# A change to a kernel

A Trainium2 kernel in raw Bass. Each change is traced through the code before it is run; then its result is given, and at the end why.

## The inputs

From the reference program:

~~~python
kernel_name = 'mk_vit_tower_d1_tok_img768_r4_ab8a28'
~~~

The reference program's inputs, by name, type and shape:

~~~text
x: float32 [64, 3, 128, 128]
L0_tok_patch_w: float32 [192, 3, 16, 16]
L0_tok_patch_b: float32 [192]
L0_tok_ln_g: float32 [192]
L0_tok_ln_b: float32 [192]
L0_tok_qkv_w: float32 [192, 576]
L0_tok_qkv_b: float32 [576]
L0_tok_proj_w: float32 [192, 192]
L0_tok_proj_b: float32 [192]
L0_tok_ff1_w: float32 [192, 768]
L0_tok_ff1_b: float32 [768]
L0_tok_ff2_w: float32 [768, 192]
L0_tok_ff2_b: float32 [192]
L0_attn_in_proj_weight: float32 [576, 192]
L0_attn_in_proj_bias: float32 [576]
L0_attn_logit_scale: float32 [12, 1, 1]
L0_attn_head_scale: float32 [12, 1, 1]
L0_attn_out_w: float32 [192, 192]
L0_attn_out_b: float32 [192]
L0_ffn_wq: float32 [192, 192]
L0_ffn_bq: float32 [192]
L0_ffn_wk: float32 [192, 192]
L0_ffn_bk: float32 [192]
L0_ffn_wv: float32 [192, 192]
L0_ffn_bv: float32 [192]
L0_ffn_wo: float32 [192, 192]
L0_ffn_bo: float32 [192]
L0_ffn_ln1_g: float32 [192]
L0_ffn_ln1_b: float32 [192]
L0_ffn_ln2_g: float32 [192]
L0_ffn_ln2_b: float32 [192]
L0_ffn_fc1_w: float32 [768, 192]
L0_ffn_fc1_b: float32 [768]
L0_ffn_fc2_w: float32 [192, 768]
L0_ffn_fc2_b: float32 [192]
L0_ffn_r_ln_g: float32 [192]
L0_ffn_r_ln_b: float32 [192]
L0_ffn_r_in_w: float32 [128, 192]
L0_ffn_r_in_b: float32 [128]
L0_ffn_r_o1_w: float32 [128, 256]
L0_ffn_r_o1_b: float32 [128]
L0_ffn_r_o2_w: float32 [64, 128]
L0_ffn_r_o2_b: float32 [64]
L0_ffn_r_o3_w: float32 [4, 64]
L0_ffn_r_o3_b: float32 [4]
L0_ffn_lra_down: float32 [3, 64, 192]
L0_ffn_lra_up: float32 [3, 192, 64]
~~~

## The kernel

This version passes the check below. Parts that the changes do not touch are left out, as marked.

~~~python
from contextlib import ExitStack
import numpy as np
# ... lines 3 to 8 stand in the diff
AX = mybir.AxisListType.X
IMAGES, SEQ, DIM, HEADS, MLP = 64, 64, 192, 12, 768
PATCH, CHANNELS = 16, 3
FEATS = CHANNELS * PATCH * PATCH
P = 128
HALF = DIM // 2
HD = DIM // HEADS
HH = HEADS // 2
TOKENS = IMAGES * SEQ
GROUP = 512
TILES = GROUP // P
GROUPS = TOKENS // GROUP
KP = FEATS // P
KM = MLP // P
PART = 256
PARTS = TOKENS // PART
UNITS = 2 * TOKENS // P
UPP = 2 * PART // P
UPG = 8
RHD, RH2, BITS = 128, 64, 2
RANK3 = 192
ROW = DIM + 8
# ... lines 31 to 36 stand in the diff
        body(i, lambda lag, i=i: 0 <= i - lag < turns)
    with engine.Fori(lags + 1, turns) as i:
        body(i, lambda lag: True)
    for i in range(turns, turns + lags):
        body(i, lambda lag, i=i: 0 <= i - lag < turns)
def sweep_pairs(engine, turns, lags, body):
# ... lines 43 to 49 left out
def wait(engine, sem, value):
    if isinstance(value, int) and value <= 0:
        return
    engine.wait_ge(sem, value)
def waits(engine, *pairs):
    values = [v for _, v in pairs]
    for v in values:
        if not isinstance(v, int):
            engine.compute_val(v)
    for (sem, _), value in zip(pairs, values):
        wait(engine, sem, value)
class Memory:
    def __init__(self, nc, ctx, phase):
        self.nc, self.ctx, self.phase, self.held = nc, ctx, phase, []
        ctx.callback(self.clear)
# ... lines 65 to 72 stand in the diff
        self.held.append(self.nc.alloc_semaphore(f"{self.phase}_{name}"))
        return self.held[-1]
    def sems(self, name, n):
        return [self.sem(f"{name}{i}") for i in range(n)]
def load_weights(nc, mem, w, ins):
    done = {k: mem.sem(f"loaded_{k}") for k in ("patch", "ff", "tok", "cos", "ffn")}
    counts = dict.fromkeys(done, 0)
    plan = {k: [] for k in done}
    def take(which, dst, src):
        plan[which].append((dst, src))
        counts[which] += 16
    def chunked(which, name, key, rows, chunks, cols, bias=None):
        w[name] = mem.sb(name, [rows + (bias is not None), chunks, cols])
# ... lines 86 to 91 left out
    def spread(which, name, key, cols):
        w[name] = mem.sb(name, [P, cols])
        take(which, w[name][:, :], ins[key].rearrange("(a n) -> a n", a=1).to_broadcast([P, cols]))
    def plain(which, name, key, rows, cols):
        w[name] = mem.sb(name, [rows, cols])
# ... lines 97 to 103 left out
    chunked("ff", "ff1", "tok_ff1_w", HALF, 2, MLP, "tok_ff1_b")
    chunked("ff", "ff2", "tok_ff2_w", P, KM, DIM)
    column("ff", "ff2_col", "tok_ff2_b", HALF, 2)
    spread("ff", "ff2_b", "tok_ff2_b", DIM)
# ... lines 108 to 114 left out
    chunked("ffn", "r_in_raw", "r_in_w", HALF, 2, RHD)
    chunked("ffn", "ffn_qkv_raw", "ffn_qkv_w", HALF, 2, 3 * DIM)
    chunked("ffn", "fc1_raw", "fc1_w", HALF, 2, MLP)
# ... lines 118 to 120 left out
    chunked("ffn", "r_o1", "r_o1_w", RHD, 2, RHD)
    column("ffn", "r_o1_b", "ffn_r_o1_b", RHD, 1)
    plain("ffn", "r_o2", "r_o2_w", RHD, RH2)
# ... lines 124 to 131 left out
    w["fold_bias"] = mem.sb("fold_bias", [1, RHD + 3 * DIM + MLP])
    for at, key, n in ((0, "ffn_r_in_b", RHD), (RHD, "ffn_qkv_b", 3 * DIM), (RHD + 3 * DIM, "ffn_fc1_b", MLP)):
        take("ffn", w["fold_bias"][0:1, at:at + n], ins[key].rearrange("(a n) -> a n", a=1))
    w["done"], w["counts"], w["plan"] = done, counts, plan
def start_loads(engine, w, which):
    for dst, src in w["plan"][which]:
        engine.dma_start(dst, src).then_inc(w["done"][which], 16)
def layer(pe, out, lhs, rhs):
# ... lines 140 to 145 stand in the diff
    return slice(n * size, (n + 1) * size)
def patch_phase(nc, w, patches, x1_dram, y_dram):
    with ExitStack() as ctx:
        mem = Memory(nc, ctx, "patch")
        raw = mem.sb("raw", [P, 2, KP, GROUP])
        xr = mem.sb("xr", [P, TILES, DIM])
        stats = mem.sb("stats", [P, TILES, 6])
        mv = mem.sb("mv", [P, TILES, 2])
        vare = mem.sb("vare", [P, TILES])
        power = mem.sb("power", [P, TILES])
        rstd = mem.sb("rstd", [P, TILES])
        posb = mem.sb("posb", [P, DIM])
# ... lines 158 to 164 stand in the diff
        ps_t = [mem.ps(f"ps_t{i}") for i in range(2)]
        ps_h = [mem.ps(f"ps_h{i}") for i in range(2)]
        ps_y = [mem.ps(f"ps_y{i}") for i in range(2)]
        raw_loaded = mem.sems("raw_loaded", 2)
        const_set = mem.sem("const_set")
        posb_set = mem.sem("posb_set")
        patched = mem.sem("patched")
        evacuated = mem.sem("evacuated")
        counted = mem.sem("counted")
        measured = mem.sem("measured")
        varied = mem.sem("varied")
        rooted = mem.sem("rooted")
        normed = mem.sem("normed")
# ... lines 178 to 183 stand in the diff
        y_summed = mem.sem("y_summed")
        y_ready = mem.sem("y_ready")
        x1_stored = mem.sem("x1_stored")
        y_stored = mem.sem("y_stored")
        with nc.Block() as block:
            @block.sync
            def _(sp):
                start_loads(sp, w, "patch")
                sp.dma_start(raw[:, 0, :, :], patches[0]).then_inc(raw_loaded[0], 16)
                start_loads(sp, w, "ff")
                def turn(i, par, active):
                    if active(0) and not (isinstance(i, int) and i == 0):
                        wait(sp, patched, TILES * (i - 1))
                        sp.dma_start(raw[:, par, :, :], patches[i]).then_inc(raw_loaded[par], 16)
                    if isinstance(i, int) and i == 1:
# ... lines 199 to 207 left out
            def _(pe):
                pe.wait_ge(w["done"]["patch"], w["counts"]["patch"])
                pe.wait_ge(const_set, 2)
                def turn(i, par, active):
                    if active(1):
                        wait(pe, placed, TILES * i)
                        for c in range(2):
                            wait(pe, xt_ready, 2 * (i - 2) + c + 1 if not (isinstance(i, int) and i < 2) else 0)
                            for t in range(TILES):
                                last = pe.transpose(ps_t[c][0:HALF, span(t, P)], x1[:, t, span(c, HALF)], w["ident"][:, :])
                            last.then_inc(turned, 1)
                    if active(0):
                        wait(pe, raw_loaded[par], 16 * (i // 2 + 1) if isinstance(i, int) else 8 * (i - par) + 16)
                        for t in range(TILES):
                            wait(pe, evacuated, TILES * i + t - 1)
                            layer(pe, ps_patch[t % 2][:, 0:DIM],
                                  [raw[:, par, k, span(t, P)] for k in range(KP)],
# ... lines 225 to 235 stand in the diff
                                if m == 0:
                                    wait(pe, gelued, KM * (i - 1) + k + 1)
                                last = pe.matmul(ps_y[m][0:HALF, :], w["ff2"][:, k, span(m, HALF)], hT[:, k, :],
                                                 start=(k == 0), stop=(k == KM - 1))
                            last.then_inc(y_summed, 1)
                sweep_pairs(pe, GROUPS, 1, turn)
            @block.scalar
            def _(act):
                act.wait_ge(w["done"]["ff"], w["counts"]["ff"])
                def turn(i, par, active):
                    if active(1):
                        for k in range(KM):
                            wait(act, hidden, KM * (i - 1) + k + 1)
                            act.activation(hT[:, k, :], ps_h[k % 2][:, :], ACT.Gelu_apprx_tanh).then_inc(gelued, 1)
# ... lines 250 to 255 left out
                        for a in range(2):
                            act.dma_start(y_dram[2 * (i - 1) + a], yT[:, :, span(a, PART)]).then_inc(y_stored, 16)
                sweep_pairs(act, GROUPS, 1, turn)
            @block.gpsimd
            def _(pool):
                pool.memset(power[:, :], -0.5).then_inc(const_set, 1)
                pool.wait_ge(w["done"]["patch"], w["counts"]["patch"])
                pool.tensor_tensor(posb[:, :], w["ln_b"][:, :], w["pe"][:, :], ALU.add).then_inc(posb_set, 1)
                pool.wait_ge(const_set, 2)
# ... lines 265 to 272 left out
                        wait(pool, x1_stored, 16 * i)
                        wait(pool, turned, 2 * i)
                        for t in range(TILES):
                            wait(pool, gained, TILES * i + t + 1)
                            pool.tensor_tensor(x1[:, t, :], xg[:, t, :], posb[:, :], ALU.add).then_inc(placed, 1)
# ... lines 278 to 291 stand in the diff
                            dve.tensor_tensor(xr[:, t, :], ps_patch[t % 2][:, 0:DIM], w["patch_b"][:, :], ALU.add).then_inc(evacuated, 1)
                            wait(dve, evacuated, TILES * i + t + 1)
                            dve.bn_stats(stats[:, t, :], xr[:, t, :]).then_inc(counted, 1)
                            dve.drain()
                            dve.bn_aggr(mv[:, t, :], stats[:, t, :]).then_inc(measured, 1)
                        wait(dve, measured, TILES * i + TILES)
                        dve.tensor_scalar(vare[:, :], mv[:, :, 1], EPS, None, ALU.add).then_inc(varied, 1)
                        wait(dve, rooted, i + 1)
                        wait(dve, gained, TILES * i)
# ... lines 301 to 306 stand in the diff
    qkv_w = w[{"tok": "tok_qkv", "cos": "cos_qkv", "ffn": "ffn_qkv"}[kind]]
    proj_w = w[{"tok": "tok_proj", "cos": "cos_proj", "ffn": "ffn_proj"}[kind]]
    loaded = w["done"][kind], w["counts"][kind]
    L_S, L_V, L_VCOPY = (9, 6, 8) if cos else (4, 5, 5)
    L_SUM, L_T, L_PV = L_S + 1, L_S + 3, L_S + 4
    L_PROJ = L_PV + 1
# ... lines 313 to 316 left out
    with ExitStack() as ctx:
        mem = Memory(nc, ctx, kind)
        xT = mem.sb("xT", [HALF + 1, 2, 2, PART])
# ... lines 320 to 356 left out
        const_set = mem.sem("const_set")
# ... lines 358 to 406 left out
        with nc.Block() as block:
            @block.sync
            def _(sp):
                def load(j, par):
                    wait(sp, v_mm, j - 1)
                    sp.dma_start(xT[0:HALF, par, :, :], x_src(j)).then_inc(x_loaded[par], 16)
# ... lines 413 to 419 left out
                sp.wait_ge(const_set, 5)
                def step(i, u, active):
                    lag, at = (7, 0) if cos else (0, 1)
                    j, par, _, r = part(i, u, lag)
                    if active(lag) and r == at:
                        waits(sp, (qk_ready if cos else k_ready, 2 * j + 2 if cos else j + 1), (scored, UPP * (j - 1)))
                        for h in range(HH):
                            rows = span(h, HD)
                            sp.dma_start(kmask[rows, par, :, h, :], qkT[rows, par, 2:4, :]).then_inc(kmask_loaded[par], 16)
                    if not cos:
                        j, par, _, r = part(i, u, L_PROJ + 1)
                        if active(L_PROJ + 1) and r == UPP - 1:
                            wait(sp, out_ready, 2 * (j + 1))
                            sp.dma_start(out_dram[j], outb[:, par, :, :]).then_inc(stored[par], 16)
                            if not (isinstance(j, int) and j + 2 >= PARTS):
                                load_res(j + 2, par)
                    j, par, _, r = part(i, u, L_V)
                    if active(L_V) and r == 0 and not (isinstance(j, int) and j + 2 >= PARTS):
# ... lines 438 to 443 left out
            def _(pe):
                pe.wait_ge(*loaded)
                pe.wait_ge(const_set, 5)
                def project_part(out, cols, par, into):
                    for m in range(2):
                        c0 = cols + m * HALF
                        last = layer(pe, out[0:HALF, span(m, PART)],
                                     [qkv_w[0:HALF, 0, c0:c0 + HALF], qkv_w[0:HALF + 1, 1, c0:c0 + HALF]],
                                     [xT[0:HALF, par, 0, :], xT[0:HALF + 1, par, 1, :]])
                    last.then_inc(into, 1)
                def step(i, u, active):
                    if active(L_S):
# ... lines 456 to 461 left out
                        for a in range(2):
                            cols = slice(t * P + a * SEQ, t * P + (a + 1) * SEQ)
                            last = pe.matmul(ps_s[ring][span(a, SEQ), 0:HH * SEQ], qkT[:, par, c, cols],
                                             kmask[:, par, c, :, cols], start=True, stop=True)
                        last.then_inc(scored, 1)
                    if active(L_T):
# ... lines 468 to 470 left out
                        for b in range(3):
                            last = pe.transpose(ps_pt[ring][:, span(b, P)],
                                                probs[:, (u - L_T) % 4, 2 * b:2 * b + 2, :].rearrange("p h k -> p (h k)"),
                                                w["ident"][:, :])
                        last.then_inc(turned, 1)
                    j, par, before, r = part(i, u, L_N)
                    if cos and active(L_N) and r == 0:
                        for t in range(2):
                            wait(pe, qkn_ready, 2 * j + t + 1)
                            wait(pe, qk_copied, 2 * min(j + 1, PARTS - 1) + t + 1 if isinstance(j, int) else 2 * (j + 1) + t + 1)
                            for m in range(4):
                                last = pe.transpose(ps_x[t][0:HALF, span(m, P)], qkn[:, t, span(m, HALF)], w["ident"][:, :])
                            last.then_inc(qkt, 1)
# ... lines 484 to 492 left out
                    if active(L_V) and r == 0:
                        if cos:
                            wait(pe, v_ready, j)
                        else:
                            wait(pe, k_ready, min(j + 2, PARTS) if isinstance(j, int) else j + 2)
                        for a in range(4):
                            for odd in range(2):
                                c0 = V0 + odd * HALF
                                last = layer(pe, ps_v[span(odd, SEQ), span(a, HALF)],
                                             [xT[0:HALF, par, 0, span(a, SEQ)], xT[0:HALF + 1, par, 1, span(a, SEQ)]],
                                             [qkv_w[0:HALF, 0, c0:c0 + HALF], qkv_w[0:HALF + 1, 1, c0:c0 + HALF]])
                        last.then_inc(v_mm, 1)
                    if active(L_PV):
# ... lines 506 to 512 left out
                        for a in range(2):
                            for b in range(3):
                                last = pe.matmul(ps_o[span(b, 2 * HD), c * P + a * SEQ:c * P + (a + 1) * SEQ],
                                                 vblk[:, par, 2 * t + a, 3 * c + b, :], probsT[:, ring, b, span(a, SEQ)],
                                                 start=True, stop=True)
                        last.then_inc(mixed, 1)
                    j, par, before, r = part(i, u, 0)
                    if active(0) and cos and r == 0:
                        wait(pe, x_loaded[par], 16 * (before + 1))
                        for t in range(2):
                            wait(pe, qk_ready, 2 * (j - 2) + t + 1 if not (isinstance(j, int) and j < 2) else 0)
                            wait(pe, qk_copied, 2 * (j - 1) + t + 1 if not (isinstance(j, int) and j < 1) else 0)
                            layer(pe, ps_x[t][:, 0:2 * DIM], [xT[0:HALF, par, 0, span(t, P)], xT[0:HALF + 1, par, 1, span(t, P)]],
                                  [qkv_w[0:HALF, 0, 0:2 * DIM], qkv_w[0:HALF + 1, 1, 0:2 * DIM]]).then_inc(qk_mm, 1)
                    if not cos and active(L_PROJ):
                        j, par, before, r = part(i, u, L_PROJ)
                        if r % 2:
# ... lines 530 to 532 left out
                            layer(pe, ps_r[:, 0:DIM], [oT[0:HALF, t, 0, :], oT[0:HALF + 1, t, 1, :]],
# ... lines 534 to 536 left out
            def _(act):
# ... lines 538 to 540 left out
                def step(i, u, active):
# ... lines 542 to 552 left out
                    if active(0) and cos and r == 1:
                        for t in range(2):
                            wait(act, qk_mm, 2 * j + t + 1)
                            wait(act, norm_summed, 2 * (j - 1) + t + 1 if not (isinstance(j, int) and j == 0) else 0)
                            act.activation(square[:, t, :], ps_x[t][:, 0:2 * DIM], ACT.Square).then_inc(squared, 1)
                            wait(act, qkn_ready, 2 * (j - 1) + t + 1 if not (isinstance(j, int) and j == 0) else 0)
# ... lines 559 to 578 left out
                    if cos and active(L_N) and r == 0:
                        for t in range(2):
# ... lines 581 to 584 left out
                            act.activation(qkT[0:HALF, par, :, span(t, P)],
                                           ps_x[t][0:HALF, :].rearrange("p (c t) -> p c t", c=4), ACT.Copy).then_inc(qk_ready, 1)
                    j, par, before, r = part(i, u, L_VCOPY)
                    if active(L_VCOPY) and r == 0:
                        wait(act, v_mm, j + 1)
                        wait(act, mixed, UPP * (j - 1))
                        for odd in range(2):
                            last = act.activation(vblk[span(odd, SEQ), par, :, :, span(odd, HD)],
                                                   ps_v[span(odd, SEQ), 0:4 * HALF].rearrange("p (a b d) -> p a b d", a=4, d=HD),
                                                  ACT.Copy)
                        last.then_inc(v_ready, 1)
                run(act, step)
            @block.gpsimd
            def _(pool):
                pool.memset(kmask[:, 0, :, :, :], 0.0).then_inc(const_set, 1)
                pool.memset(kmask[:, 1, :, :, :], 0.0).then_inc(const_set, 1)
# ... lines 601 to 626 left out
            def _(dve):
                dve.memset(xT[HALF:HALF + 1, :, :, :], 1.0).then_inc(const_set, 1)
                dve.memset(qkT[HALF:P, :, :, :], 0.0).then_inc(const_set, 1)
                if not cos:
                    dve.memset(oT[HALF:HALF + 1, :, :, :], 1.0)
                dve.memset(vblk[:, :, :, :, :], 0.0).then_inc(const_set, 1)
# ... lines 633 to 638 left out
                dve.wait_ge(const_set, 5)
                def step(i, u, active):
# ... lines 641 to 652 left out
                    if active(L_S):
# ... lines 654 to 659 left out
                        dve.tensor_tensor(shifted[:, ring, :, :], scores,
                                          rowmax[:, ring, :].unsqueeze(2).to_broadcast([P, HH, SEQ]), ALU.subtract).then_inc(shift_done, 1)
# ... lines 662 to 669 left out
                    if cos and active(0) and r == 1:
# ... lines 671 to 679 left out
                        dve.tensor_scalar(rnorm[:, :, :].bitcast(I32), floor2[:, :, :].bitcast(I32), -0.5, float(RSQRT_BITS),
                                          ALU.mult, ALU.add).then_inc(guessed, 1)
                    j, par, before, r = part(i, u, 4)
                    if cos and active(4) and r == 0:
# ... lines 684 to 695 left out
                        for t in range(2):
                            wait(dve, qk_copied, 2 * j + t + 1)
                            wait(dve, qkt, 2 * (j - 1) + t + 1 if not (isinstance(j, int) and j == 0) else 0)
# ... lines 699 to 705 left out
                        wait(dve, kmask_loaded[par], 16 * HH * before)
                        dve.tensor_copy(qkT[0:HALF, par, 2:4, :],
                                        ps_x[0][0:HALF, :].rearrange("p (c t) -> p c t", c=2)).then_inc(k_ready, 1)
                run(dve, step)
def mlp_phase(nc, w, x2_dram, h_dram, big):
    with ExitStack() as ctx:
# ... lines 712 to 718 stand in the diff
        mv = mem.sb("mv", [P, TILES, 2])
        vare = mem.sb("vare", [P, TILES])
        power = mem.sb("power", [P, TILES])
        rstd = mem.sb("rstd", [P, TILES])
        un = mem.sb("un", [P, TILES, DIM])
        ps_t = [mem.ps(f"ps_t{i}") for i in range(2)]
        ps_u = [mem.ps(f"ps_u{i}") for i in range(2)]
        ps_h = [mem.ps(f"ps_h{i}") for i in range(2)]
        ps_f = [mem.ps(f"ps_f{i}") for i in range(2)]
        const_set = mem.sem("const_set")
# ... lines 729 to 734 stand in the diff
        summed = mem.sem("summed")
        added = mem.sem("added")
        counted, measured = mem.sem("counted"), mem.sem("measured")
        varied, rooted = mem.sem("varied"), mem.sem("rooted")
        normed = mem.sem("normed")
        u_turned = mem.sem("u_turned")
        u_ready = mem.sem("u_ready")
        h_stored = mem.sem("h_stored")
        with nc.Block() as block:
            @block.sync
            def _(sp):
# ... lines 746 to 754 left out
            @block.tensor
            def _(pe):
                pe.wait_ge(const_set, 2)
                def turn(i, active):
                    if active(1):
# ... lines 760 to 767 stand in the diff
                            wait(pe, u_ready, 2 * (i - 3) + c + 1 if not (isinstance(i, int) and i < 3) else 0)
                            for t in range(TILES):
                                last = pe.transpose(ps_u[c][0:HALF, span(t, P)], un[:, t, span(c, HALF)], w["ident"][:, :])
                            last.then_inc(u_turned, 1)
                    if active(0):
                        wait(pe, x2_loaded, 16 * (i + 1))
                        for c in range(2):
                            wait(pe, xt_ready, 2 * (i - 1) + c + 1 if not (isinstance(i, int) and i < 1) else 0)
                            for t in range(TILES):
                                last = pe.transpose(ps_t[c][0:HALF, span(t, P)], x2[:, t, span(c, HALF)], w["ident"][:, :])
                            last.then_inc(turned, 1)
                    if active(1):
                        wait(pe, gelued, KM * i)
                        for t in range(TILES):
                            wait(pe, added, TILES * (i - 1) + t - 1)
                            layer(pe, ps_f[t % 2][:, 0:DIM], [hT[:, k, span(t, P)] for k in range(KM)],
# ... lines 784 to 786 left out
            def _(act):
                def turn(i, active):
                    if active(1):
                        for k in range(KM):
                            wait(act, hidden, KM * (i - 1) + k + 1)
                            wait(act, summed, TILES * (i - 1))
                            act.activation(hT[:, k, :], ps_h[k % 2][:, :], ACT.Gelu_apprx_tanh).then_inc(gelued, 1)
# ... lines 794 to 801 left out
            def _(pool):
                pool.memset(power[:, :], -0.5).then_inc(const_set, 1)
                pool.wait_ge(const_set, 2)
# ... lines 805 to 807 left out
                        wait(pool, added, TILES * (i - 1))
                        pool.tensor_tensor(x2b[:, :, :], x2[:, :, :],
                                           w["ff2_b"][:, :].unsqueeze(1).to_broadcast([P, TILES, DIM]), ALU.add).then_inc(biased, 1)
                        wait(pool, varied, i)
                        pool.tensor_tensor(rstd[:, :], vare[:, :], power[:, :], ALU.pow).then_inc(rooted, 1)
# ... lines 813 to 825 stand in the diff
                        for t in range(TILES):
                            n = TILES * (i - 1) + t + 1
                            wait(dve, summed, n)
                            dve.tensor_tensor(h[:, t, :], ps_f[t % 2][:, 0:DIM], x2b[:, t, :], ALU.add).then_inc(added, 1)
                            wait(dve, added, n)
# ... lines 831 to 837 left out
                        for t in range(TILES):
                            last = dve.tensor_scalar(un[:, t, :], h[:, t, :], mv[:, t, 0:1], rstd[:, t:t + 1],
                                                     ALU.subtract, ALU.mult)
                        last.then_inc(normed, 1)
                sweep(dve, GROUPS, 2, turn)
def fold_phase(nc, w):
    jobs = (("r_in", "r_ln", RHD, 0), ("ffn_qkv", "ln1", 3 * DIM, RHD), ("fc1", "ln2", MLP, RHD + 3 * DIM))
    pieces = [(name, norm, a, min(a + 512, n), at) for name, norm, n, at in jobs for a in range(0, n, 512)]
    with ExitStack() as ctx:
        mem = Memory(nc, ctx, "fold")
        bias_row = mem.sb("bias_row", [1, RHD + 3 * DIM + MLP])
# ... lines 849 to 853 left out
        with nc.Block() as block:
            @block.tensor
            def _(pe):
                pe.wait_ge(w["done"]["ffn"], w["counts"]["ffn"])
                for (name, norm, a, b, at), bank in zip(pieces, banks):
                    raw = w[name + "_raw"]
                    layer(pe, bank[0:1, 0:b - a], [w[norm + "_b"][:, c:c + 1] for c in range(2)],
                          [raw[:, c, a:b] for c in range(2)]).then_inc(shifted, 1)
            @block.vector
            def _(dve):
                dve.wait_ge(w["done"]["ffn"], w["counts"]["ffn"])
                dve.wait_ge(w["done"]["cos"], w["counts"]["cos"])
# ... lines 866 to 872 left out
                for n, (name, norm, a, b, at) in enumerate(pieces):
# ... lines 874 to 878 left out
            def _(sp):
# ... lines 880 to 883 left out
def router_phase(nc, w, big, h_dram, h4_dram, z_dram, bits_dram, zn_dram):
    with ExitStack() as ctx:
        mem = Memory(nc, ctx, "router")
        oT = mem.sb("oT", [HALF + 1, 2, GROUP])
# ... lines 888 to 900 left out
        znT = mem.sb("znT", [HALF + 1, 2, GROUP])
        eT = mem.sb("eT", [P, GROUP])
        esum = mem.sb("esum", [P, 8])
        emean = mem.sb("emean", [P, 8])
        h1 = mem.sb("h1", [P, GROUP])
        h2 = mem.sb("h2", [RH2 + 1, GROUP])
# ... lines 907 to 911 left out
        ps_t = [mem.ps(f"ps_t{i}") for i in range(2)]
        ps_e, ps_1, ps_2, ps_l = (mem.ps(f"ps_{x}") for x in "e12l")
        const_set = mem.sem("const_set")
# ... lines 915 to 935 left out
        with nc.Block() as block:
            @block.sync
            def _(sp):
                def turn(i, active):
# ... lines 940 to 947 left out
                    if active(2):
                        wait(sp, znt_ready, 2 * (i - 1))
                        for a in range(2):
                            sp.dma_start(zn_dram[2 * (i - 2) + a], znT[0:HALF, :, span(a, PART)]).then_inc(zn_stored, 16)
# ... lines 952 to 960 left out
            def _(pe):
                pe.wait_ge(const_set, 5)
                def turn(i, active):
                    if active(3):
                        wait(pe, mean_ready, i - 2)
                        wait(pe, h1_ready, i - 3)
                        layer(pe, ps_1[:, :].rearrange("p (b n) -> p b n", n=SEQ), [w["r_o1"][:, 0, :], w["r_o1"][:, 1, :]],
                              [eT[:, :].rearrange("p (b n) -> p b n", n=SEQ),
                               emean[:, :].unsqueeze(2).to_broadcast([P, 8, SEQ])]).then_inc(h1_mm, 1)
                    if active(1):
                        wait(pe, o_ready, 2 * i)
                        for t in range(TILES):
                            wait(pe, added, TILES * (i - 1) + t - 1)
                            layer(pe, ps_a[t % 2][:, 0:DIM], halves(oT, span(t, P)),
# ... lines 975 to 979 left out
                    if active(2):
                        wait(pe, zn_ready, i - 1)
                        for c in range(2):
                            wait(pe, znt_ready, 2 * (i - 3) + c + 1 if not (isinstance(i, int) and i < 3) else 0)
                            for t in range(TILES):
                                last = pe.transpose(ps_t[c][0:HALF, span(t, P)], zn[:, t, span(c, HALF)], w["ident"][:, :])
                            last.then_inc(turned, 1)
                    if active(3):
                        wait(pe, h2_ready, i - 2)
                        wait(pe, route_step, RS * (i - 3))
                        for t in range(TILES):
                            last = pe.matmul(ps_l[:, span(t, 2 * BITS)], h2[:, span(t, P)], w["r_o3"][:, :], start=True, stop=True)
                        last.then_inc(l_mm, 1)
                    if active(2):
                        wait(pe, znt_ready, 2 * (i - 1))
                        wait(pe, e_ready, i - 2)
                        layer(pe, ps_e[:, :], [w["r_in"][0:HALF, 0, :], w["r_in"][0:HALF + 1, 1, :]],
                              halves(znT, slice(0, GROUP))).then_inc(e_mm, 1)
                sweep(pe, GROUPS, 3, turn)
            @block.scalar
            def _(act):
                def turn(i, active):
# ... lines 1002 to 1015 left out
                    if active(2):
                        for c in range(2):
# ... lines 1018 to 1020 left out
                            act.activation(znT[0:HALF, c, :], ps_t[c][0:HALF, :], ACT.Copy).then_inc(znt_ready, 1)
# ... lines 1022 to 1026 left out
            def _(pool):
                pool.memset(power[:, :], -0.5).then_inc(const_set, 1)
                pool.wait_ge(const_set, 5)
# ... lines 1030 to 1037 left out
            def _(dve):
                dve.memset(oT[HALF:HALF + 1, :, :], 1.0).then_inc(const_set, 1)
                dve.memset(znT[HALF:HALF + 1, :, :], 1.0).then_inc(const_set, 1)
                dve.memset(h2[RH2:RH2 + 1, :], 1.0).then_inc(const_set, 1)
                dve.memset(route[:, :, :], 0.0).then_inc(const_set, 1)
                dve.wait_ge(const_set, 5)
                def turn(i, active):
                    if active(1):
# ... lines 1046 to 1064 left out
                        for t in range(TILES):
                            dve.tensor_scalar(z[:, t, :], h4[:, t, :], mv[:, t, 0:1], rstd[:, t:t + 1],
                                              ALU.subtract, ALU.mult).then_inc(z_ready, 1)
# ... lines 1068 to 1070 left out
                        for t in range(TILES):
                            last = dve.tensor_scalar(zn[:, t, :], z[:, t, :], rz[:, t:t + 1], None, ALU.mult)
                        last.then_inc(zn_ready, 1)
                    if active(3):
# ... lines 1075 to 1079 left out
                        pairs = logits[:, :, :].rearrange("p t (b l) -> p t b l", l=2)
                        dve.tensor_tensor(beat[:, :, :], pairs[:, :, :, 1], pairs[:, :, :, 0], ALU.is_gt).then_inc(route_step, 1)
# ... lines 1082 to 1086 left out
                        dve.tensor_tensor(route[:, :, 3], route[:, :, 1], both[:, :], ALU.subtract).then_inc(route_step, 1)
                        dve.tensor_tensor(route[:, :, 4], route[:, :, 0], both[:, :], ALU.subtract).then_inc(route_step, 1)
                        dve.scalar_tensor_tensor(beat[:, :, 0], route[:, :, 0], -1.0, route[:, :, 1], ALU.mult, ALU.subtract).then_inc(select_step, 1)
# ... lines 1090 to 1101 left out
def last_phase(nc, w, h5_dram, bits_dram, h4_dram, out_dram):
    with ExitStack() as ctx:
        mem = Memory(nc, ctx, "last")
        h5 = mem.sb("h5", [P, TILES, DIM])
        h5r = mem.sb("h5r", [P, TILES, DIM])
        bits = mem.sb("bits", [P, TILES, 8])
        h4 = mem.sb("h4", [P, TILES, DIM])
        select = mem.sb("select", [P, TILES, 8])
        stats = mem.sb("stats", [P, TILES, 6])
        mv = mem.sb("mv", [P, TILES, 2])
        vare = mem.sb("vare", [P, TILES])
# ... lines 1113 to 1119 stand in the diff
        outT = mem.sb("outT", [HALF, 2, GROUP])
        down = mem.sb("down", [P, TILES, RANK3])
        downT = mem.sb("downT", [HALF, 2, GROUP])
        base = mem.sb("base", [P, TILES, DIM])
        fin = mem.sb("fin", [P, TILES, DIM])
        ps_t = [mem.ps(f"ps_t{i}") for i in range(2)]
        ps_h = [mem.ps(f"ps_h{i}") for i in range(2)]
        ps_f = [mem.ps(f"ps_f{i}") for i in range(2)]
        ps_d = [mem.ps(f"ps_d{i}") for i in range(2)]
        const_set = mem.sem("const_set")
        h5_loaded, r_loaded, s_loaded = mem.sem("h5_loaded"), mem.sem("r_loaded"), mem.sem("s_loaded")
        counted, measured = mem.sem("counted"), mem.sem("measured")
# ... lines 1132 to 1137 stand in the diff
        biased = mem.sem("biased")
        out_ready = mem.sem("out_ready")
        o_turned, ot_ready = mem.sem("o_turned"), mem.sem("ot_ready")
        downed, down_ready = mem.sem("downed"), mem.sem("down_ready")
        d_turned, dt_ready = mem.sem("d_turned"), mem.sem("dt_ready")
        upped = mem.sem("upped")
# ... lines 1144 to 1146 left out
        with nc.Block() as block:
            @block.sync
            def _(sp):
# ... lines 1150 to 1167 left out
            def _(pe):
                pe.wait_ge(const_set, 2)
                def transposes(source, into, rows=HALF):
                    for c in range(2):
                        for t in range(TILES):
                            last = pe.transpose(ps_t[c][0:rows, span(t, P)], source[:, t, span(c, HALF)], w["ident"][:, :])
                        last.then_inc(into, 1)
                def second(i, t):
                    wait(pe, biased, TILES * (i - 2) + t - 1)
                    layer(pe, ps_f[t % 2][:, 0:DIM], [hT[:, k, span(t, P)] for k in range(KM)],
# ... lines 1178 to 1188 stand in the diff
                        wait(pe, xt_ready, 2 * (i - 1) if not isinstance(i, int) else 2 * min(i - 1, GROUPS))
                        transposes(out, o_turned)
                    if active(1):
                        wait(pe, normed, i)
                        wait(pe, ot_ready, 2 * (i - 2))
                        if isinstance(i, int):
                            wait(pe, dt_ready, 2 * (i - 3))
                        transposes(xn, turned)
                    if active(3):
                        wait(pe, ot_ready, 2 * (i - 2))
                        for t in range(TILES):
# ... lines 1200 to 1204 left out
                            layer(pe, ps_d[t % 2][:, 0:RANK3], [outT[:, c, span(t, P)] for c in range(2)],
# ... lines 1206 to 1210 left out
                    if active(3):
                        wait(pe, down_ready, TILES * (i - 2))
                        wait(pe, xt_ready, 2 * i if not isinstance(i, int) else 2 * min(i, GROUPS))
# ... lines 1214 to 1217 left out
                    if active(3):
                        wait(pe, dt_ready, 2 * (i - 2))
                        for t in range(TILES):
                            if t >= 2:
                                wait(pe, fin_ready, TILES * (i - 3) + t - 1)
                            layer(pe, ps_d[t % 2][:, 0:DIM], [downT[:, c, span(t, P)] for c in range(2)],
# ... lines 1224 to 1226 left out
            def _(act):
                def turn(i, active):
                    if active(2):
                        for k in range(KM):
                            wait(act, hidden, KM * (i - 2) + k + 1)
                            wait(act, summed, TILES * (i - 2))
                            act.activation(hT[:, k, :], ps_h[k % 2][:, :], ACT.Gelu).then_inc(gelued, 1)
                    if active(3):
                        for c in range(2):
                            wait(act, o_turned, 2 * (i - 3) + c + 1)
                            wait(act, downed, TILES * (i - 3))
                            act.activation(outT[:, c, :], ps_t[c][0:HALF, :], ACT.Copy).then_inc(ot_ready, 1)
                        for c in range(2):
                            wait(act, d_turned, 2 * (i - 3) + c + 1)
                            wait(act, upped, TILES * (i - 3))
                            act.activation(downT[:, c, :], ps_t[c][0:HALF, :], ACT.Copy).then_inc(dt_ready, 1)
                sweep(act, GROUPS, 3, turn)
            @block.gpsimd
            def _(pool):
                pool.memset(power[:, :], -0.5).then_inc(const_set, 1)
                pool.wait_ge(const_set, 2)
# ... lines 1248 to 1251 left out
                    if active(3):
                        wait(pool, s_loaded, 32 * (i - 2))
                        wait(pool, out_ready, TILES * (i - 2))
                        wait(pool, fin_ready, TILES * (i - 3))
                        pool.tensor_tensor(base[:, :, :], h4[:, :, :], out[:, :, :], ALU.add).then_inc(based, 1)
# ... lines 1257 to 1263 stand in the diff
                        for t in range(TILES):
                            n = TILES * (i - 1) + t + 1
                            dve.bn_stats(stats[:, t, :], h5[:, t, :]).then_inc(counted, 1)
                            dve.drain()
                            dve.bn_aggr(mv[:, t, :], stats[:, t, :]).then_inc(measured, 1)
# ... lines 1269 to 1271 left out
                        wait(dve, turned, 2 * (i - 1))
                        for t in range(TILES):
                            last = dve.tensor_scalar(xn[:, t, :], h5[:, t, :], mv[:, t, 0:1], rstd[:, t:t + 1],
                                                     ALU.subtract, ALU.mult)
                        last.then_inc(normed, 1)
# ... lines 1277 to 1283 stand in the diff
                            wait(dve, downed, TILES * (i - 3) + t + 1)
                            if t == 0:
                                wait(dve, d_turned, 2 * (i - 3))
                            dve.tensor_tensor(down[:, t, :].rearrange("p (k r) -> p k r", k=3),
                                              ps_d[t % 2][:, 0:RANK3].rearrange("p (k r) -> p k r", k=3),
# ... lines 1289 to 1311 left out
def vit_tower(nc, ins, out, scratch):
    tiles4 = lambda x: x.rearrange("(g t) p f -> g p t f", t=TILES)
    tiles2 = lambda x: x.rearrange("(g t) p f -> g p t f", t=2)
    s = scratch
    with ExitStack() as ctx:
# ... lines 1317 to 1324 stand in the diff
            mlp_phase(nc, w, tiles4(s["x2"]), tiles4(s["h"]), big)
            attention_phase(nc, w, "cos", lambda j: big[0:HALF, :, bass.ds(PART * j, PART)], None, None, big)
            fold_phase(nc, w)
            router_phase(nc, w, big, tiles4(s["h"]), tiles4(s["h4"]), tiles4(s["zb"])[:, :, :, 0:DIM],
                         tiles4(s["zb"])[:, :, :, DIM:ROW], s["zn"])
# ... lines 1330 to 1334 left out
COLUMNS = {"tok_ff2_b": HALF, "head_scale": HALF, "ffn_r_o1_b": RHD, "ffn_r_o2_b": RH2, **dict.fromkeys(NORMS, HALF)}
UNSPREAD = [k for k in COLUMNS if k != "tok_ff2_b"]
def positions():
    pos = np.arange(SEQ, dtype=np.float32)[:, None]
    i = np.arange(DIM // 2, dtype=np.float32)[None, :]
# ... lines 1340 to 1343 left out
def lay_out(inputs):
    x = {k.replace("L0_", ""): np.asarray(v) for k, v in inputs.items()}
    side = x["x"].shape[2] // PATCH
    tokens = x["x"].reshape(IMAGES, CHANNELS, side, PATCH, side, PATCH).transpose(1, 3, 5, 0, 2, 4).reshape(KP, P, GROUPS, GROUP)
    def qkv(wt):
        v = wt[..., 2 * DIM:].reshape(*wt.shape[:-1], HEADS // 2, 2, HD)
        v = np.swapaxes(v, -3, -2).reshape(*wt.shape[:-1], DIM)
        return np.concatenate([wt[..., :2 * DIM], v], axis=-1)
    a = {
# ... lines 1353 to 1355 left out
        "ident": np.eye(P, dtype=np.float32),
# ... lines 1357 to 1379 left out
def kernel(**inputs):
# ... lines 1381 to 1384 left out
    ins = {k: nc.dram_tensor(f"in_{k}", v.shape, mybir.dt.from_np(v.dtype), kind="ExternalInput").ap() for k, v in arrays.items()}
    out = nc.dram_tensor("out", (TOKENS // P, P, DIM), F32, kind="ExternalOutput").ap()
    scratch = {k: nc.dram_tensor(f"scratch_{k}", shape, F32, kind="Internal").ap() for k, shape in SCRATCH.items()}
# ... lines 1388 to 1390 left out
~~~

## The check

Each version is built for the chip and then run in the instruction-level simulator with its race detector on. The run must end, and the outputs must be finite and agree with the reference within bounds. A version can fail by a data race, a semaphore race, a deadlock, NaN or inf, wrong values, a read of memory that it has not written, or a refusal by the build. The simulator fills memory that was never written with NaN and refuses most reads of bytes that still belong to an earlier tile.

## Change 1, to the kernel above

~~~diff
--- before.py
+++ after.py
@@ -3,6 +3,7 @@
 import concourse.bass as bass
 from concourse import mybir
 F32 = mybir.dt.float32
+F32R = mybir.dt.float32r
 I32 = mybir.dt.int32
 ALU = mybir.AluOpType
 ACT = mybir.ActivationFunctionType
@@ -31,6 +32,7 @@
 EPS = 1e-5
 LOGIT_SCALE_MAX = float(np.log(100.0))
 NORM_MIN2 = 1e-24
+HIGH_BITS = -(1 << 12)
 RSQRT_BITS = 0x5F3759DF
 def sweep(engine, turns, lags, body):
     for i in range(lags + 1):
@@ -65,8 +67,8 @@
     def clear(self):
         self.nc.clear_and_free_semaphores(self.held)
         self.nc.all_engine_barrier()
-    def sb(self, name, shape):
-        return self.ctx.enter_context(self.nc.sbuf_tensor(f"{self.phase}_{name}", shape, F32))
+    def sb(self, name, shape, dtype=F32):
+        return self.ctx.enter_context(self.nc.sbuf_tensor(f"{self.phase}_{name}", shape, dtype))
     def ps(self, name, shape=(P, 512)):
         return self.ctx.enter_context(self.nc.psum_tensor(f"{self.phase}_{name}", list(shape), F32))
     def sem(self, name):
@@ -140,6 +142,24 @@
     for n, (a, b) in enumerate(zip(lhs, rhs)):
         last = pe.matmul(out, a, b, start=(n == 0), stop=(n == len(lhs) - 1))
     return last
+def split_layer(pe, out, lhs, rhs):
+    pairs = [(a[m], b[n]) for a, b in zip(lhs, rhs) for m, n in ((0, 0), (0, 1), (1, 0))]
+    for n, (a, b) in enumerate(pairs):
+        last = pe.matmul(out, a, b, start=(n == 0), stop=(n == len(pairs) - 1))
+    return last
+def split(dve, x, masked, high, low, steps, n):
+    dve.tensor_scalar(masked.bitcast(I32), x.bitcast(I32), HIGH_BITS, None, ALU.bitwise_and).then_inc(steps, 1)
+    wait(dve, steps, n + 1)
+    dve.tensor_copy(high, masked).then_inc(steps, 1)
+    return dve.tensor_tensor(low, x, masked, ALU.subtract)
+def split_weights(dve, w, name, steps):
+    for c in range(2):
+        last = split(dve, *(w[x][0:HALF + c, c, :] for x in (name, "masked", f"{name}_high", f"{name}_low")), steps, 2 * c)
+    return last
+def split_chunk(high, low, k):
+    return [(high[0:HALF + c, c, span(k, P)], low[0:HALF + c, c, span(k, P)]) for c in range(2)]
+def split_halves(x):
+    return [(x[0:HALF + c, 0, c, :], x[0:HALF + c, 1, c, :]) for c in range(2)]
 def halves(x, cols):
     return [x[0:HALF, 0, cols], x[0:HALF + 1, 1, cols]]
 def span(n, size):
@@ -158,7 +178,8 @@
         xn = mem.sb("xn", [P, TILES, DIM])
         xg = mem.sb("xg", [P, TILES, DIM])
         x1 = mem.sb("x1", [P, TILES, DIM])
-        xT = mem.sb("xT", [HALF + 1, 2, GROUP])
+        xm = mem.sb("xm", [HALF, GROUP])
+        xT = mem.sb("xT", [HALF + 1, 2, 2, GROUP], F32R)
         hT = mem.sb("hT", [P, KM, GROUP])
         yT = mem.sb("yT", [HALF, 2, GROUP])
         ps_patch = [mem.ps(f"ps_patch{i}") for i in range(2)]
@@ -178,6 +199,9 @@
         gained = mem.sem("gained")
         placed = mem.sem("placed")
         turned = mem.sem("turned")
+        weight_step = mem.sem("weight_step")
+        weight_split = mem.sem("weight_split")
+        xt_step = mem.sem("xt_step")
         xt_ready = mem.sem("xt_ready")
         hidden = mem.sem("hidden")
         gelued = mem.sem("gelued")
@@ -225,11 +249,11 @@
                                   [w["patch_w"][:, k, :] for k in range(KP)]).then_inc(patched, 1)
                     if active(1):
                         wait(pe, w["done"]["ff"], w["counts"]["ff"])
+                        wait(pe, weight_split, 1)
                         wait(pe, xt_ready, 2 * i)
                         for k in range(KM):
                             wait(pe, gelued, KM * (i - 1) + k - 1)
-                            layer(pe, ps_h[k % 2][:, :], [w["ff1"][0:HALF, 0, span(k, P)], w["ff1"][0:HALF + 1, 1, span(k, P)]],
-                                  halves(xT, slice(0, GROUP))).then_inc(hidden, 1)
+                            split_layer(pe, ps_h[k % 2][:, :], split_chunk(w["ff1_high"], w["ff1_low"], k), split_halves(xT)).then_inc(hidden, 1)
                         for m in range(2):
                             wait(pe, y_ready, 2 * (i - 1) + m - 1)
                             for k in range(KM):
@@ -278,14 +302,17 @@
                 sweep_pairs(pool, GROUPS, 1, turn)
             @block.vector
             def _(dve):
-                dve.memset(xT[HALF:HALF + 1, :, :], 1.0).then_inc(const_set, 1)
+                dve.memset(xT[HALF:HALF + 1, 0, :, :].bitcast(F32), 1.0)
+                dve.memset(xT[HALF:HALF + 1, 1, :, :].bitcast(F32), 0.0).then_inc(const_set, 1)
                 dve.wait_ge(w["done"]["patch"], w["counts"]["patch"])
                 def turn(i, par, active):
                     if active(1):
                         for c in range(2):
                             wait(dve, turned, 2 * (i - 1) + c + 1)
                             wait(dve, hidden, KM * (i - 1))
-                            dve.tensor_copy(xT[0:HALF, c, :], ps_t[c][0:HALF, :]).then_inc(xt_ready, 1)
+                            wait(dve, xt_ready, 2 * (i - 1) + c)
+                            split(dve, ps_t[c][0:HALF, :], xm[:, :], xT[0:HALF, 0, c, :], xT[0:HALF, 1, c, :],
+                                  xt_step, 4 * (i - 1) + 2 * c).then_inc(xt_ready, 1)
                     if active(0):
                         for t in range(TILES):
                             wait(dve, patched, TILES * i + t + 1)
@@ -301,6 +328,9 @@
                         for t in range(TILES):
                             dve.tensor_scalar(xn[:, t, :], xr[:, t, :], mv[:, t, 0:1], rstd[:, t:t + 1],
                                               ALU.subtract, ALU.mult).then_inc(normed, 1)
+                    if isinstance(i, int) and i == 0:
+                        dve.wait_ge(w["done"]["ff"], w["counts"]["ff"])
+                        split_weights(dve, w, "ff1", weight_step).then_inc(weight_split, 1)
                 sweep_pairs(dve, GROUPS, 1, turn)
 def attention_phase(nc, w, kind, x_src, res_dram, out_dram, big):
     cos = kind == "cos"
@@ -712,7 +742,8 @@
         mem = Memory(nc, ctx, "mlp")
         x2 = mem.sb("x2", [P, TILES, DIM])
         x2b = mem.sb("x2b", [P, TILES, DIM])
-        xT = mem.sb("xT", [HALF + 1, 2, GROUP])
+        xm = mem.sb("xm", [HALF, GROUP])
+        xT = mem.sb("xT", [HALF + 1, 2, 2, GROUP], F32R)
         hT = mem.sb("hT", [P, KM, GROUP])
         h = mem.sb("h", [P, TILES, DIM])
         stats = mem.sb("stats", [P, TILES, 6])
@@ -729,6 +760,7 @@
         x2_loaded = mem.sem("x2_loaded")
         biased = mem.sem("biased")
         turned = mem.sem("turned")
+        xt_step = mem.sem("xt_step")
         xt_ready = mem.sem("xt_ready")
         hidden = mem.sem("hidden")
         gelued = mem.sem("gelued")
@@ -760,8 +792,7 @@
                         wait(pe, xt_ready, 2 * i)
                         for k in range(KM):
                             wait(pe, gelued, KM * (i - 1) + k - 1)
-                            layer(pe, ps_h[k % 2][:, :], [w["ff1"][0:HALF, 0, span(k, P)], w["ff1"][0:HALF + 1, 1, span(k, P)]],
-                                  halves(xT, slice(0, GROUP))).then_inc(hidden, 1)
+                            split_layer(pe, ps_h[k % 2][:, :], split_chunk(w["ff1_high"], w["ff1_low"], k), split_halves(xT)).then_inc(hidden, 1)
                     if active(2):
                         wait(pe, normed, i - 1)
                         for c in range(2):
@@ -813,13 +844,16 @@
                 sweep(pool, GROUPS, 2, turn)
             @block.vector
             def _(dve):
-                dve.memset(xT[HALF:HALF + 1, :, :], 1.0).then_inc(const_set, 1)
+                dve.memset(xT[HALF:HALF + 1, 0, :, :].bitcast(F32), 1.0)
+                dve.memset(xT[HALF:HALF + 1, 1, :, :].bitcast(F32), 0.0).then_inc(const_set, 1)
                 def turn(i, active):
                     if active(0):
                         for c in range(2):
                             wait(dve, turned, 2 * i + c + 1)
                             wait(dve, hidden, KM * i)
-                            dve.tensor_copy(xT[0:HALF, c, :], ps_t[c][0:HALF, :]).then_inc(xt_ready, 1)
+                            wait(dve, xt_ready, 2 * i + c)
+                            split(dve, ps_t[c][0:HALF, :], xm[:, :], xT[0:HALF, 0, c, :], xT[0:HALF, 1, c, :],
+                                  xt_step, 4 * i + 2 * c).then_inc(xt_ready, 1)
                     if active(1):
                         wait(dve, biased, i)
                         wait(dve, h_stored, 16 * (i - 1))
@@ -1113,7 +1147,8 @@
         power = mem.sb("power", [P, TILES])
         rstd = mem.sb("rstd", [P, TILES])
         xn = mem.sb("xn", [P, TILES, DIM])
-        xT = mem.sb("xT", [HALF + 1, 2, GROUP])
+        xm = mem.sb("xm", [HALF, GROUP])
+        xT = mem.sb("xT", [HALF + 1, 2, 2, GROUP], F32R)
         hT = mem.sb("hT", [P, KM, GROUP])
         ffb = mem.sb("ffb", [P, 2, DIM])
         out = mem.sb("out", [P, TILES, DIM])
@@ -1132,6 +1167,9 @@
         varied, rooted = mem.sem("varied"), mem.sem("rooted")
         normed = mem.sem("normed")
         turned = mem.sem("turned")
+        weight_step = mem.sem("weight_step")
+        weight_split = mem.sem("weight_split")
+        xt_step = mem.sem("xt_step")
         xt_ready = mem.sem("xt_ready")
         hidden, gelued = mem.sem("hidden"), mem.sem("gelued")
         summed = mem.sem("summed")
@@ -1178,11 +1216,11 @@
                           [w["fc2"][:, k, :] for k in range(KM)]).then_inc(summed, 1)
                 def turn(i, active):
                     if active(2):
+                        wait(pe, weight_split, 1)
                         wait(pe, xt_ready, 2 * (i - 1))
                         for k in range(KM):
                             wait(pe, gelued, KM * (i - 2) + k - 1)
-                            layer(pe, ps_h[k % 2][:, :], [w["fc1"][0:HALF, 0, span(k, P)], w["fc1"][0:HALF + 1, 1, span(k, P)]],
-                                  halves(xT, slice(0, GROUP))).then_inc(hidden, 1)
+                            split_layer(pe, ps_h[k % 2][:, :], split_chunk(w["fc1_high"], w["fc1_low"], k), split_halves(xT)).then_inc(hidden, 1)
                     if active(3):
                         wait(pe, out_ready, TILES * (i - 2))
                         wait(pe, dt_ready, 2 * (i - 3))
@@ -1257,7 +1295,9 @@
                 sweep(pool, GROUPS, 3, turn)
             @block.vector
             def _(dve):
-                dve.memset(xT[HALF:HALF + 1, :, :], 1.0).then_inc(const_set, 1)
+                dve.memset(xT[HALF:HALF + 1, 0, :, :].bitcast(F32), 1.0)
+                dve.memset(xT[HALF:HALF + 1, 1, :, :].bitcast(F32), 0.0).then_inc(const_set, 1)
+                split_weights(dve, w, "fc1", weight_step).then_inc(weight_split, 1)
                 def turn(i, active):
                     if active(1):
                         wait(dve, h5_loaded, 16 * i)
@@ -1277,7 +1317,9 @@
                         for c in range(2):
                             wait(dve, turned, 2 * (i - 1) + c + 1)
                             wait(dve, hidden, KM * (i - 1))
-                            dve.tensor_copy(xT[0:HALF, c, :], ps_t[c][0:HALF, :]).then_inc(xt_ready, 1)
+                            wait(dve, xt_ready, 2 * (i - 1) + c)
+                            split(dve, ps_t[c][0:HALF, :], xm[:, :], xT[0:HALF, 0, c, :], xT[0:HALF, 1, c, :],
+                                  xt_step, 4 * (i - 1) + 2 * c).then_inc(xt_ready, 1)
                     if active(3):
                         wait(dve, s_loaded, 32 * (i - 2))
                         for t in range(TILES):
@@ -1317,8 +1359,10 @@
         mem = Memory(nc, ctx, "weights")
         w = {}
         load_weights(nc, mem, w, ins)
-        for name, cols in (("r_in", RHD), ("ffn_qkv", 3 * DIM), ("fc1", MLP)):
+        for name, cols in (("r_in", RHD), ("ffn_qkv", 3 * DIM), ("fc1", MLP), ("masked", MLP)):
             w[name] = mem.sb(name, [HALF + 1, 2, cols])
+        for name in ("ff1_high", "ff1_low", "fc1_high", "fc1_low"):
+            w[name] = mem.sb(name, [HALF + 1, 2, MLP], F32R)
         patch_phase(nc, w, ins["patches"], tiles4(s["x1"]), s["y"])
         attention_phase(nc, w, "tok", lambda j: s["y"][j], tiles2(s["x1"]), tiles2(s["x2"]), None)
         with nc.sbuf_tensor("by_token", [HALF, 2, TOKENS], F32) as big:
~~~

### Trace

1. Hunks in order.
- Constants `F32R` and `HIGH_BITS = -4096`; `Memory.sb` takes a dtype.
- New helpers `split_layer` (six matmuls), `split` (mask, copy, subtract on VectorE, two increments of `steps`), `split_weights`, `split_chunk`, `split_halves`.
- patch: new `xm` [96, 512]; `xT` becomes [97, 2, 2, 512] F32R; semaphores `weight_step`, `weight_split`, `xt_step`.
- patch PE: waits `weight_split` 1, `split_layer` into `ps_h[k % 2]`.
- patch DVE: two memsets of row 96, a new `xt_ready` wait, `split` from `ps_t[c]`, and `split_weights("ff1")` at the end of trip 0.
- mlp: the same buffers, `xt_step`, `split_layer` on `ff1_high/low`, `split` with count `4 * i + 2 * c`.
- last: the same as patch, with `split_weights("fc1")` before the sweep.
- weights: `masked` [97, 2, 768] F32 and four F32R tensors of the same shape.

2. The activation `split`, patch phase. The mask writes `xm` and increments `xt_step`; `wait(dve, steps, n + 1)` precedes the copy and the subtract.
- i=1, c=0: n=0, mask gives 1, wait 1, copy gives 2. c=1: n=2, mask gives 3, wait 3, copy gives 4.
- i=2, c=0: n=4, mask gives 5.
- i=8, c=1: n=30, wait 31, total 32.
The counts match, so the copy and subtract read a finished `xm`. The mlp form `4 * i + 2 * c` gives the same sequence from i=0 to i=7.

3. Can the next mask overwrite `xm` while the previous copy and subtract still read it? The line `wait(dve, xt_ready, 2 * (i - 1) + c)` stands before each mask. For i=1, c=1 it waits for 1, the subtract of c=0. For i=2, c=0 it waits for 2. For i=8, c=1 it waits for 15. The subtract is therefore complete, and the copy stands ahead of it in VectorE's strict FIFO queue. The same wait also keeps the next mask's increment of `xt_step` behind the earlier split. This hazard is closed by that line in all three phases.

4. PE reading `xT`. `wait(pe, xt_ready, 2 * i)` covers both subtracts of the group; the high copies come earlier on the same queue. Overwriting `xT` is held by `wait(dve, hidden, KM * (i - 1))`, and `hidden` still rides on the last matmul of each group. Row 96 is set by two memsets, with `const_set` on the second, and PE waits `const_set` 2 (Pool gives the other). High row 1.0 and low row 0.0 give bias_high + bias_low + 0. `turned` waits for `xt_ready`, which now follows the subtract, the last reader of `ps_t[c]`.

5. Shapes of `split_layer`. For c=0 both operands have 96 rows, for c=1 both have 97. lhs is [rows, 128], rhs is [rows, 512], the output is one bank. `start` is set on pair 0 only and `stop` on pair 5. The dropped low×low term is about 2^-22 relative, far inside any sensible bound.

6. `split_weights`, counts. c=0: n=0, mask gives 1, wait 1, copy gives 2, subtract carries no increment. c=1: n=2, mask gives 3, wait 3, copy gives 4, subtract increments `weight_split`. Is `masked` reused inside? c=0 uses `masked[0:96, 0, :]` and c=1 uses `masked[0:97, 1, :]`, which are disjoint bytes. The second use in the last phase comes after `all_engine_barrier` in `clear`.

7. Can different increments meet a wait on `weight_step`? Unlike step 3, no wait stands between the subtract of c=0 and the mask of c=1. All increments come from VectorE instructions in one queue: mask0, copy0, mask1, copy1. The wait for 1 is passed before copy0 issues. The wait for 3 stands before copy1, so at that point only mask0, copy0 and mask1 can have incremented, and 3 needs all three. The value is unambiguous.

8. Who writes the weights before the split reads them? In patch, `dve.wait_ge(w["done"]["ff"], ...)` precedes it; `ff1` has 97 rows through its bias argument, and the rows read match those the old matmul read (`0:HALF, 0` and `0:HALF + 1, 1`). Is it emitted once? `isinstance(i, int) and i == 0` holds only on the peeled first trip; the body of `sweep_pairs` is left out, but the SP code uses the same test. SP issues the `ff` loads before its loop, so the wait cannot close a cycle. PE waits `weight_split` only in `active(1)`, after its trip-0 work that VectorE needs. In mlp, the split weights come from the patch phase behind barriers. In last, `w["fc1"]` is written in `fold_phase`, which ends with a barrier; its writing lines are left out, and the rows read are again those of the old matmul.

9. Space per partition. The weights grow by 5 × 2 × 768 × 4 = 30720 bytes for the whole kernel. Each of the three phases grows by 4096 for `xT` and 2048 for `xm`. `big` holds 32768 bytes from the mlp phase to the router phase. Printed weights: `ff1`, `fc1_raw`, `fc1` at 6144 each, the 576-column tensors and `ff2` at 4608 each, `fold_bias` 5888. With the unseen ones this is about 70 to 80 KiB, now about 110 KiB. The attention buffers (`kmask` 2×2×6×256×4 = 24576, `qkT` 8192, and others) are mostly left out, so no total can be formed; the visible parts with `big` come to about 175 KiB against about 208 KiB usable. PSUM is unchanged.

10. Operand legality. The mask reads one PSUM input viewed as I32; the subtract has one PSUM input and one SBUF input, which respects the Trainium skill's "PSUM — Partial Sum Buffer" limit of one PSUM tensor input per VectorE instruction. All new SBUF inputs start at partition 0. By the Trainium skill's "DVE: scalar operands, raw-bit mode, write accounting and state across instructions", AND is exact in raw-bit mode with a raw 32-bit immediate, so -4096 is 0xFFFFF000 and clears the low 12 mantissa bits. If the immediate were taken otherwise, high + low would still equal x only while `masked` stays finite. Both matmul operands are F32R with an even moving size of 512. The matmul operands are produced by copy and subtract with F32R outputs, while row 96 is written through an F32 view; whether the build accepts that producer, the Trainium skill does not say.

11. Weighing. Every new cross-engine read has a wait with a matching count, and no certain fault was found. The riskiest new access is the mask's rewrite of the single `xm`, closed by `wait(dve, xt_ready, 2 * (i - 1) + c)`. The open risks are a build refusal over F32R producers or SBUF space in the attention phases, and both rest on matters the printed lines do not decide. The forecast is a pass.

Verdict before the run: it passes the check (chance of passing: 66 in 100).

### Result

The version passed the check.

## Why change 1 passed

A near version failed with a data race:

~~~text
RaceCondition: Single-core race (core 0)
WRITE(patch_xm) without proper synchronization with prior op READ(patch_xm) which is DVE instruction #28, but this WRITE is only synchronized with DVE instructions through #26.
Prior Instruction I-987 : DVE TensorTensor out=[dt.float32r@patch_xT_set+1024:[[2048, 96], [1, 512]]] in=[dt.float32@patch_ps_t0_set:[[512, 96], [1, 512]], dt.float32@patch_xm_set:[[512, 96], [1, 512]]] op=AluOpType.subtract  update:S[patch_xt_ready]++1
[cut]
~~~

From that version to this one:

~~~diff
--- before.py
+++ after.py
@@ -311,4 +311,5 @@
                             wait(dve, turned, 2 * (i - 1) + c + 1)
                             wait(dve, hidden, KM * (i - 1))
+                            wait(dve, xt_ready, 2 * (i - 1) + c)
                             split(dve, ps_t[c][0:HALF, :], xm[:, :], xT[0:HALF, 0, c, :], xT[0:HALF, 1, c, :],
                                   xt_step, 4 * (i - 1) + 2 * c).then_inc(xt_ready, 1)
@@ -851,4 +852,5 @@
                             wait(dve, turned, 2 * i + c + 1)
                             wait(dve, hidden, KM * i)
+                            wait(dve, xt_ready, 2 * i + c)
                             split(dve, ps_t[c][0:HALF, :], xm[:, :], xT[0:HALF, 0, c, :], xT[0:HALF, 1, c, :],
                                   xt_step, 4 * i + 2 * c).then_inc(xt_ready, 1)
@@ -1316,4 +1318,5 @@
                             wait(dve, turned, 2 * (i - 1) + c + 1)
                             wait(dve, hidden, KM * (i - 1))
+                            wait(dve, xt_ready, 2 * (i - 1) + c)
                             split(dve, ps_t[c][0:HALF, :], xm[:, :], xT[0:HALF, 0, c, :], xT[0:HALF, 1, c, :],
                                   xt_step, 4 * (i - 1) + 2 * c).then_inc(xt_ready, 1)
~~~

The weakest place is `xm`, one [HALF, GROUP] buffer that every activation `split` reuses: the mask writes it, then the copy and the subtract read it. Inside `split`, `wait(dve, steps, n + 1)` orders the mask before its readers only. Nothing there holds the next mask back until the previous subtract, `tensor_tensor(low, x, masked, ALU.subtract)`, has finished.

For c=0, the wait on `hidden` already covers the previous group's subtracts, because TensorE waited on `xt_ready` before those matmuls. For c=1, the waits on `turned` and `hidden` say nothing of the subtract of c=0 in the same group. The line that does is `wait(dve, xt_ready, 2 * (i - 1) + c)` (in mlp, `2 * i + c`), because `xt_ready` rides on the subtract. For i=1, c=1 it needs 1, the subtract of c=0.

The near version lacks this line in all three phases. Its message names I-987, the subtract reading `patch_ps_t0_set` and `patch_xm_set`, as the prior read (#28). The write of `patch_xm` is synchronized only through #26; likely it is the mask of c=1, and #26 the mask of c=0.

The rule comes from the message: a VectorE write after a VectorE read needs a wait or an explicit drain, and queue order does not count. The earlier version had no `xm`. The Trainium skill's "VectorE: DVE Perf Modes" measures same-engine read-after-write only, so harm on a chip is not run.

The trace in hindsight. Step 3 decided it, with the right line and counts 1, 2 and 15.

Step 10 is false in "If the immediate were taken otherwise, high + low would still equal x only while `masked` stays finite": a finite `masked` is not enough, since with a wrong mask the subtract can round, and `low` need not be small, so the dropped low×low term can matter.

Step 3's cover for the copy rested on queue order, which the message rejects for the subtract; the checker accepted it here, where the later subtract's increment is waited on. Steps 8 and 9 rested on left-out lines, and step 9's totals were guesses. The pass settles both open doubts for the build: SBUF space and the F32-view memsets of row 96.

To carry over. When a change adds a single scratch buffer that one engine writes and then reads in each trip, check that a wait or an explicit drain before the next write covers the last reader of the previous trip. The race detector does not accept VectorE queue order for this.
